# A change to a kernel

A Trainium2 kernel in raw Bass for eight cores. Each change is traced through the code before it is run; then its result is given, and at the end why.

## The inputs

From the reference program:

~~~python
kernel_name = 'mk_adaln_d1_jaxref_1024_5a232f'
~~~

The reference program's inputs, by name, type and shape, before any split over the cores:

~~~text
L0_attn_x: float32 [8, 4096, 1024]
L0_attn_norm1_w: float32 [1024]
L0_attn_norm1_b: float32 [1024]
L0_attn_wq: float32 [1024, 1024]
L0_attn_bq: float32 [1024]
L0_attn_wk: float32 [1024, 1024]
L0_attn_bk: float32 [1024]
L0_attn_wv: float32 [1024, 1024]
L0_attn_bv: float32 [1024]
L0_attn_wg: float32 [1024, 1024]
L0_attn_bg: float32 [1024]
L0_attn_wo: float32 [1024, 1024]
L0_attn_bo: float32 [1024]
L0_attn_gn_w: float32 [1024]
L0_attn_gn_b: float32 [1024]
L0_attn_norm2_w: float32 [1024]
L0_attn_norm2_b: float32 [1024]
L0_attn_w_in: float32 [1024, 5460]
L0_attn_b_in: float32 [5460]
L0_attn_w_out: float32 [2730, 1024]
L0_attn_b_out: float32 [1024]
L0_ffn_gamma1: float32 [1024]
L0_ffn_Wq: float32 [1024, 1024]
L0_ffn_bq: float32 [1024]
L0_ffn_Wdown: float32 [1024, 64]
L0_ffn_bdown: float32 [64]
L0_ffn_Wup: float32 [64, 2048]
L0_ffn_bup: float32 [2048]
L0_ffn_Wo: float32 [1024, 1024]
L0_ffn_bo: float32 [1024]
L0_ffn_gamma2: float32 [1024]
L0_ffn_Wg: float32 [1024, 8]
L0_ffn_bg: float32 [8]
L0_ffn_We: float32 [8, 1024, 1024]
L0_c: float32 [8, 1024]
L0_wmod: float32 [1024, 6144]
~~~

## The kernel

This version passes the check below. Parts that the changes do not touch are left out, as marked.

~~~python
import contextlib
import numpy as np
import concourse.bass as bass
import concourse.mybir as mybir
from concourse.bass_utils import run_bass_kernel_spmd
F32 = mybir.dt.float32
BF16 = mybir.dt.bfloat16
AF = mybir.ActivationFunctionType
ALU = mybir.AluOpType
AXL = mybir.AxisListType
D = 1024
NCH = 8
H = 16
HD = 64
T = 4096
TT = 256
NT = T // TT
CB = 128
NHID = 2730
NPD = 2816
NPC = 22
EPS1 = 1e-5
EPSR = 1e-6
# ... lines 24 to 52 left out
    wu, wg = w_in[:, :NHID], w_in[:, NHID:]
# ... lines 54 to 69 left out
        self.engine = engine
        return self
    def go(self, ins, name):
        ins.then_inc(self.sems[name], 1)
        self.count[name] = self.count.get(name, 0) + 1
        self.name = name
# ... lines 76 to 80 left out
def build(nc):
# ... lines 82 to 86 left out
    W_h = {k: din(k, [D, D]) for k in ("wq", "wk", "wv", "wg", "wo")}
    winp_h = din("winp", [D, 2 * NPD])
    woutp_h = din("woutp", [NPD, D])
    fWq_h = din("fWq", [D, D])
    fWdown_h = din("fWdown", [D, HD])
    fWup_h = din("fWup", [HD, 3 * D])
    fWo_h = din("fWo", [D, D])
    fWg_h = din("fWg", [D, 8])
    fWe_h = din("fWe", [8, D, D])
# ... lines 96 to 110 left out
    xf_s = dsc("xf_s", [T, D])
    MODS = ("sa", "A", "ga", "sb", "B", "gb")
    mod_s = dsc("mod_s", [6, 128, D])
    class Semaphores(dict):
        part = "s"
        def __missing__(self, name):
            self[name] = nc.alloc_semaphore(name=self.part + "_" + name)
            return self[name]
    S = Semaphores()
    dve_turn, act_turn, pool_turn = InTurn(S), InTurn(S), InTurn(S)
    def next_part(name):
        nc.clear_and_free_semaphores(list(S.values()))
        nc.all_engine_barrier()
        S.clear()
        S.part = name
        for turn in (dve_turn, act_turn, pool_turn):
            turn.count.clear()
    big = contextlib.ExitStack()
    def sb(name, shape, dt, stack):
        return stack.enter_context(nc.sbuf_tensor(name, list(shape), dt))
    NSUB = T // 128
    identb = sb("identb", [128, 128], BF16, big)
# ... lines 133 to 135 left out
    browA = sb("browA", [128, D], BF16, big)
    browB = sb("browB", [64, D], BF16, big)
# ... lines 138 to 147 stand in the diff
    GBLK = sb("GBLK", [128, 8], F32, wst)
    mods = {k: sb("mod_" + k, [128, D], F32, wst) for k in ("sa", "A")}
# ... lines 150 to 167 left out
    def s_sync(e):
# ... lines 169 to 175 left out
        for k in FMV:
            e.dma_start(out=fm(k)[:], in_=fmv_h[k]).then_inc(S["small"], 16)
# ... lines 178 to 185 left out
        e.wait_ge(S["modst"], 16 * 4)
# ... lines 187 to 193 stand in the diff
            e.dma_start(out=dst[:], in_=src).then_inc(S["w_ld"], 16)
        e.wait_ge(S["w_ld"], 16 * 9)
    def s_act(e):
        do = act_turn.on(e)
        e.wait_ge(S["cvec"], 16)
        do(e.activation(out=siluc[:], in_=c_sb[:], func=AF.Silu), "siluc")
        for s in range(3):
            strip_load(e, s, 4, 8, "stripA")
        for s in range(12):
            e.wait_ge(S["mod_mm"], s + 1)
            k = MODS[s // 2]
            do.go(e.activation(out=mods[k][:, 512 * (s % 2):512 * (s % 2 + 1)], in_=pb[s % 4][:],
                               func=AF.Identity,
                               bias=np.float32(1.0 if k in ("A", "B") else 0.0)), "modE")
# ... lines 208 to 210 left out
        do = dve_turn.on(e)
        e.wait_ge(S["siluc"], 1)
        do(e.tensor_copy(out=crep[:].rearrange("p (k m) -> p k m", m=128),
                         in_=siluc[:].unsqueeze(2).broadcast_to([128, 8, 128])), "crep")
# ... lines 215 to 227 left out
        do(e.tensor_scalar_mul(out=fm("bq")[:], in0=fm("bq")[:], scalar1=0.125), "va")
        do(e.tensor_scalar_mul(out=fm("f_bq")[:], in0=fm("f_bq")[:], scalar1=0.125), "va")
# ... lines 230 to 262 left out
    hrs = [sb("r_hrs%d" % i, [128, D], BF16, p1s) for i in range(2)]
    xnT = [sb("r_xnT%d" % i, [128, NCH * TT], BF16, p1s) for i in range(2)]
    qf, kf, gf = ([sb("r_%s%d" % (k, i), [128, NCH * TT], BF16, p1s) for i in range(2)]
                  for k in ("qf", "kf", "gf"))
    vt = [sb("r_vt%d" % i, [128, D], BF16, p1s) for i in range(3)]
# ... lines 268 to 272 left out
    sqb = sb("r_sqb", [128, D], F32, p1s)
    gnb = sb("r_gnb", [128, D], BF16, p1s)
    wf = sb("r_wf", [128, D], BF16, p1s)
    bst = sb("r_bst", [128, 12], F32, p1s)
# ... lines 277 to 283 stand in the diff
    sub_ok = lambda n: 0 <= n < NSUB
    tile_ok = lambda tau: 0 <= tau < NT
    ring_of, ring_wo, places = [], [], 0
    for s in SLOTS:
        tau, k = tiled(s)
        if tile_ok(tau):
# ... lines 290 to 302 stand in the diff
            if sub_ok(n):
# ... lines 304 to 312 left out
        for i in range(NH):
            e.wait_ge(S["xbst%d" % i], 16 * (NSUB // NH))
    def p1_pe(e):
# ... lines 316 to 337 left out
        def norm_transposes(tau):
            s = 2 * tau - 3
            for b in range(2):
                if b == 0 and sub_ok(s - 2):
                    e.wait_ge(S["gTE"], 8 * (s - 1))
# ... lines 343 to 352 left out
                tr.then_inc(S["xT"], 1)
        def project_fm(tau, key, base, groups):
            xv = tv(xnT[tau % 2])
            e.wait_ge(S["xTE"], 8 * (tau + 1))
            for j in groups:
                bank = ring_bank(("pE", 28 * tau + base + j + 1))
                for kc in range(NCH):
                    mm = e.matmul(bank[:, 0:TT], wv_[key][:, kc, 128 * j:128 * (j + 1)], xv[:, kc, :],
                                  start=(kc == 0), stop=(kc == NCH - 1))
                mm.then_inc(S["pj"], 1)
        def project_v(tau):
            xv = tv(xnT[tau % 2])
            for i in range(4):
                b, hf = i // 2, i % 2
                bank = ring_bank(("pE", 28 * tau + 16 + i + 1))
                for kc in range(NCH):
                    e.matmul(bank[:, 0:512], xv[:, kc, 128 * b:128 * (b + 1)],
                             wv_["wv"][:, kc, 512 * hf:512 * (hf + 1)], start=(kc == 0), stop=False)
# ... lines 371 to 377 stand in the diff
                tr = e.transpose(pb[4][:].bitcast(BF16)[:, 128 * j:128 * (j + 1)],
                                 tv(kf[s // 2 % 2])[:, j, 128 * (s % 2):128 * (s % 2 + 1)], identb[:])
            tr.then_inc(S["kT"], 1)
        def output(n):
            w = wf[:].rearrange("p (c t) -> p c t", t=128)
            e.wait_ge(S["gt"], n + 1)
            for hf in range(2):
# ... lines 385 to 388 left out
                e.matmul(bank[:, 0:512], sel_rows("bo"), bias_rows("bo", hf),
                         start=False, stop=True).then_inc(S["wo"], 1)
        def gate_transposes(n):
# ... lines 392 to 398 stand in the diff
            tr.then_inc(S["gT"], 1)
        def retention(s):
            v = vt[s % 3][:]
            e.wait_ge(S["sp"], 4 * s + 4)
            e.wait_ge(S["qt"], s + 1)
# ... lines 404 to 407 left out
            for j in range(NCH):
# ... lines 409 to 415 left out
                                  start=False, stop=(hh == 1))
# ... lines 417 to 423 stand in the diff
                    mm = e.matmul(pb[4][64 * hh:64 * (hh + 1), 64 * j:64 * (j + 1)], Kd[:, o:o + 64],
                                  v[:, o:o + 64], start=True, stop=True, tile_position=(0, 64 * hh))
            mm.then_inc(S["GU"], 1)
        e.wait_ge(S["zero"], 1)
        for s in SLOTS:
# ... lines 429 to 436 left out
            if sub_ok(s):
# ... lines 438 to 450 stand in the diff
                retention(s)
    def p1_act(e):
        do = act_turn.on(e)
        pe_group = {}
        def evict(out, n, func, **kw):
            g = pe_group["n"] = pe_group.get("n", 0) + 1
            e.wait_ge(S["pj"], g)
            bank = pb[2 + ring_of[g - 1] % 2]
            do.go(e.activation(out=out, in_=bank[:, 0:n], func=func, **kw), "pE")
# ... lines 460 to 465 stand in the diff
                var = m.rearrange("p (a b) -> p a b", b=2)[:, :, 1]
                if sub_ok(n + 1):
# ... lines 468 to 472 left out
            if sub_ok(n):
                do(e.activation(out=sm1[:], in_=m[:, 0:1], func=AF.Copy, scale=m[:, 1:2]), "aa")
                do(e.activation(out=sm1[:], in_=sm1[:], func=AF.Copy, scale=np.float32(-1.0)), "aa")
                if n >= 2:
# ... lines 477 to 520 stand in the diff
                for hh in range(2):
# ... lines 522 to 525 left out
            for j in range(NCH):
                if tile_ok(tau):
                    if k == 0:
                        evict(tv(kf[p])[:, j, :], TT, AF.Identity, bias=fm("bk")[:, j:j + 1])
                    else:
# ... lines 531 to 547 stand in the diff
        do(e.memset(mv[:], 1.0), "va")
        do(e.memset(Gbd[:], 0.0), "zero")
        def masked(s, half):
            for hh in range(2):
                o = 128 * (8 * hh + 4 * half)
                e.wait_ge(S["St"], 4 * s + 2 * half + 2)
                do.go(e.tensor_tensor(out=spt[:, o:o + 512], in0=pb[hh][:], in1=DTc[:, o:o + 512],
                                      op=ALU.mult), "sp")
        for s in SLOTS:
            n = s - 1
            if sub_ok(n):
# ... lines 559 to 563 left out
                e.wait_ge(S["GU"], n + 1)
# ... lines 565 to 570 left out
            if sub_ok(n):
# ... lines 572 to 576 left out
                e.wait_ge(S["gq"], 2 * n + 2)
# ... lines 578 to 639 left out
            if sub_ok(n):
                for hf in range(2):
                    e.wait_ge(S["wo"], 2 * n + hf + 1)
# ... lines 643 to 646 left out
            if sub_ok(n):
# ... lines 648 to 650 left out
                                  in_=xs[n % 2][:, 512 * hf:512 * (hf + 1)]), "va")
# ... lines 652 to 659 stand in the diff
    p1s.close()
# ... lines 661 to 669 stand in the diff
    nr2 = [sb("nr2_%d" % i, [128, D], BF16, p2s) for i in range(4)]
# ... lines 671 to 675 left out
    bst2 = sb("bst2", [128, 12], F32, p2s)
# ... lines 677 to 683 stand in the diff
    def p2_sync(e):
# ... lines 685 to 712 left out
# ... lines 713 to 724 stand in the diff
                if f == 0:
                    e.wait_ge(S["nrm"], 4 * (t + 1))
                if 4 * t + f >= 2:
                    e.wait_ge(S["xTE"], 2 * (4 * t + f - 1))
# ... lines 729 to 733 left out
                tr.then_inc(S["xT"], 1)
        def output(t, i):
            n = 4 * t + i
            if i == 0:
                e.wait_ge(S["sv"], NPC * (t + 1))
            if n == 0:
                e.wait_ge(S["wout"], 16)
            for hf in range(2):
# ... lines 742 to 747 left out
                e.matmul(bank[:, 0:512], sel_rows("b_out"), bias_rows("b_out", hf),
                         start=False, stop=True).then_inc(S["wo"], 1)
        norm_transposes(0, range(4))
        for t in range(NT2):
            e.wait_ge(S["xTE"], 8 * (t + 1))
# ... lines 753 to 765 stand in the diff
# ... lines 766 to 771 left out
    def p2_act(e):
        do = act_turn.on(e)
# ... lines 774 to 780 left out
        def norm_out(t):
            if t:
                e.wait_ge(S["uv"], 2 * NPC * t)
            for f in range(4):
                e.wait_ge(S["xT"], 4 * t + f + 1)
                for c in range(2):
                    ch = 2 * f + c
                    do.go(e.activation(out=xt2v[:, ch, :],
                                       in_=pb[4 + f % 2][:].bitcast(BF16)[:, 512 * c:512 * (c + 1)],
                                       func=AF.Identity, scale=fm("w2")[:, ch:ch + 1],
                                       bias=fm("b2")[:, ch:ch + 1]), "xTE")
        rstd(0)
        norm_out(0)
        for t in range(NT2):
            for j in range(NPC):
                m = NPC * t + j
                e.wait_ge(S["uv"], 2 * m + 1)
                if m >= 2:
                    e.wait_ge(S["sv"], m - 1)
                do.go(e.activation(out=su2[m % 2][:], in_=pb[2 * (j % 2)][:, 0:TT2], func=AF.Silu,
                                   bias=fm("cuv")[:, 2 * j:2 * j + 1]), "su")
# ... lines 802 to 805 left out
    def p2_dve(e):
        do = dve_turn.on(e)
# ... lines 808 to 827 left out
        for t in range(NT2):
            if t:
                e.wait_ge(S["wo"], 8 * t)
            for j in range(NPC):
                m = NPC * t + j
                e.wait_ge(S["uv"], 2 * m + 2)
# ... lines 834 to 841 left out
            for h in range(8 * t, 8 * t + 8):
# ... lines 843 to 846 left out
                e.wait_ge(S["wo"], h + 1)
# ... lines 848 to 851 left out
    with nc.Block() as blk:
# ... lines 853 to 856 left out
        blk.tensor(p2_pe)
# ... lines 858 to 886 stand in the diff
    ln3 = sb("ln3", [128, 8], F32, p3s)
    rstd3 = sb("rstd3", [128, 4], F32, p3s)
# ... lines 889 to 938 stand in the diff
                for kc in range(NCH):
# ... lines 940 to 947 stand in the diff
                    mm = e.matmul(pb[2 + n % 2][:, 0:TT], wqv[:, kc, 128 * j:128 * (j + 1)],
                                  hv[:, kc, :], start=(kc == 0), stop=(kc == NCH - 1))
                mm.then_inc(S["pj3"], 1)
                n += 1
                for kind in range(3):
                    e.wait_ge(S["pE3"], max(n - 1, 33 * tau + 1))
                    e.matmul(pb[2 + n % 2][:, 0:TT],
                             fWu_sb[:, D * kind + 128 * j:D * kind + 128 * (j + 1)], z_bf[:],
                             start=True, stop=True).then_inc(S["pj3"], 1)
                    n += 1
        def value_transposes(tau):
# ... lines 959 to 969 stand in the diff
# ... lines 970 to 983 left out
        def values(s):
# ... lines 985 to 991 stand in the diff
                vo = 128 * (8 * (s % 2) + g)
                for par in range(2):
                    for sw in range(2):
                        vc, pc = vo + 64 * (par ^ sw), 64 * (8 * par + g) + 32 * sw
                        for q4 in range(4):
                            rows = slice(32 * q4, 32 * (q4 + 1))
                            mm = e.matmul(pb[4 + q4][64 * par:64 * (par + 1), 32 * g:32 * (g + 1)],
                                          v[rows, vc:vc + 64], p[rows, pc:pc + 32],
                                          start=(sw == 0), stop=(sw == 1),
                                          tile_position=(32 * q4, 64 * par))
# ... lines 1002 to 1055 stand in the diff
                                   scale=np.float32(0.125), bias=fm("f_bq")[:, j:j + 1]), "pE3")
                n += 1
                for kind in range(3):
                    e.wait_ge(S["pj3"], n + 1)
                    dst = vv3[:, :, j] if kind == 2 else kv3[:, :, kind, j]
                    do.go(e.activation(out=dst, in_=quads(pb[2 + n % 2]), func=AF.Identity,
                                       bias=fm("f_bup")[:, 8 * kind + j:8 * kind + j + 1]), "pE3")
                    n += 1
        def values_out(tau):
            if tau >= 2:
                e.wait_ge(S["O3"], 8 * (tau - 1))
            for b in range(2):
                e.wait_ge(S["vT3"], 2 * tau + b + 1)
                do.go(e.activation(out=VT[tau % 2][:, D * b:D * (b + 1)],
                                   in_=pb[4 + 3 * b][:].bitcast(BF16)[:, 0:D], func=AF.Copy), "vTE3")
# ... lines 1071 to 1092 stand in the diff
                do(e.activation(out=rho3[:, i:i + 1], in_=ln3[:, i:i + 1], func=AF.Exp,
# ... lines 1094 to 1103 stand in the diff
                                bias=np.float32(EPS1)), "aa")
                do.go(e.activation(out=rstd3[:, i:i + 1], in_=ln3[:, 4 + i:5 + i], func=AF.Exp,
                                   scale=np.float32(-0.5)), "rs3")
    def p3_dve(e):
        do = dve_turn.on(e)
        e.wait_ge(S["k3"], 16 * 4)
# ... lines 1110 to 1116 stand in the diff
                    e.wait_ge(S["O3"], 4 * n + 4)
# ... lines 1118 to 1120 left out
            if 0 <= s < NSUB:
# ... lines 1122 to 1127 left out
                do(e.reduce_max(out=smx[:, 0:16], in_=Smv, axis=AXL.X), "va")
# ... lines 1129 to 1152 stand in the diff
                e.wait_ge(S["exp3"], s + 1)
                do(e.reduce_sum(out=smx[:, 16:32], in_=Smv, axis=AXL.X), "va")
                do(e.reciprocal(out=smx[:, 32:48], in_=smx[:, 16:32]), "va")
                do(e.tensor_tensor(out=Pmv, in0=Smv,
                                   in1=smx[:, 32:48].unsqueeze(2).broadcast_to([128, 16, 64]),
# ... lines 1158 to 1166 stand in the diff
                    do(e.bn_stats(out=bst[:, 6 * hf:6 * (hf + 1)],
# ... lines 1168 to 1186 stand in the diff
        blk.vector(p3_dve)
        blk.scalar(p3_act)
        blk.tensor(p3_pe)
# ... lines 1190 to 1197 stand in the diff
    x14 = [sb("x14_%d" % i, [128, D], F32, p4s) for i in range(2)]
# ... lines 1199 to 1205 left out
    g4 = sb("g4", [128, 16], F32, p4s)
# ... lines 1207 to 1213 stand in the diff
        e.dma_start(out=bgrep[:], in_=fbgrep_h).then_inc(S["k4"], 16)
# ... lines 1215 to 1288 left out
        do = act_turn.on(e)
# ... lines 1290 to 1316 left out
        do = dve_turn.on(e)
# ... lines 1318 to 1349 left out
        do = pool_turn.on(e)
# ... lines 1351 to 1387 left out
        wq=g("L0_attn_wq"), wk=g("L0_attn_wk"), wv=g("L0_attn_wv"),
        wg=g("L0_attn_wg"), wo=g("L0_attn_wo"),
        winp=wp, woutp=woutp,
# ... lines 1391 to 1418 left out
~~~

## The check

Each version is built for the chip and then run in the instruction-level simulator with its race detector on. The run must end, and the outputs must be finite and agree with the reference within bounds. A version can fail by a data race, a semaphore race, a deadlock, NaN or inf, wrong values, a read of memory that it has not written, or a refusal by the build. The simulator fills memory that was never written with NaN and refuses most reads of bytes that still belong to an earlier tile.

## Change 1, to the kernel above

~~~diff
--- before.py
+++ after.py
@@ -138,10 +138,15 @@
     brows = {"bv": (browA, 0), "bo": (browA, 64), "b_out": (browB, 0)}
     sel_rows = lambda k: onesel[brows[k][1]:brows[k][1] + 64, :]
     bias_rows = lambda k, hf: brows[k][0][brows[k][1]:brows[k][1] + 64, 512 * hf:512 * (hf + 1)]
+    wbig = sb("wbig", [128, 4 * NCH * D], BF16, big)
+    region = [wbig[:, NCH * D * i:NCH * D * (i + 1)] for i in range(4)]
+    ahead = {k: nc.alloc_semaphore(name="ahead_" + k) for k in
+             ["w3"] + ["winp%d" % i for i in range(11)]}
     pb = [big.enter_context(nc.psum_tensor(f"pb{i}", [128, 512], F32)) for i in range(8)]
     fm = lambda k: fmt[k]
     wst = contextlib.ExitStack()
-    wsb = {k: sb("w_" + k, [128, NCH * D], BF16, wst) for k in W_h}
+    wsb = {k: region[i] for i, k in enumerate(("wq", "wk", "wv", "wg"))}
+    wsb["wo"] = sb("w_wo", [128, NCH * D], BF16, wst)[:]
     DTc = sb("sb_DTc", [128, H * 128], BF16, wst)
     GROWc = sb("sb_GROWc", [128, 8 * 128], BF16, wst)
     GCOLW = sb("sb_GCOLW", [128, D], BF16, wst)
@@ -187,7 +192,7 @@
         e.wait_ge(S["small"], 16 * (2 + len(FMV)))
     def s_pool(e):
         for k in ("wq", "wk", "wv", "wg", "wo"):
-            e.dma_start(out=wsb[k][:].rearrange("p (c n) -> p c n", n=D),
+            e.dma_start(out=wsb[k].rearrange("p (c n) -> p c n", n=D),
                         in_=W_h[k].rearrange("(c p) n -> p c n", p=128)).then_inc(S["w_ld"], 16)
         for dst, src in ((DTc, cons_h["DTc"]), (GROWc, cons_h["GROWc"]), (GCOLW, cons_h["GCOLWc"]),
                          (identb, cons_h["identc"])):
@@ -277,7 +282,7 @@
     mv = sb("r_mv", [128, 2 * 4], F32, p1s)
     sm1 = sb("r_sm1", [128, 1], F32, p1s)
     gst = sb("r_gst", [128, 6 * 16], F32, p1s)
-    wv_ = {k: wsb[k][:].rearrange("p (c n) -> p c n", n=D) for k in wsb}
+    wv_ = {k: wsb[k].rearrange("p (c n) -> p c n", n=D) for k in wsb}
     tv = lambda t: t[:].rearrange("p (c t) -> p c t", t=TT)
     SLOTS = range(-7, NSUB + 3)
     tiled = lambda s: (s // 2 + 1, s % 2)
@@ -290,13 +295,12 @@
             n = 8 if k == 0 else 4
             ring_of += range(places, places + n)
             places += n
-        for hf in range(2):
-            if tile_ok(tau):
-                ring_of += range(places, places + 4)
-                places += 4
-            if hf == 0 and sub_ok(s - 2):
-                ring_wo += range(places, places + 2)
-                places += 2
+        if tile_ok(tau):
+            ring_of += range(places, places + 8)
+            places += 8
+        if sub_ok(s - 2):
+            ring_wo += range(places, places + 2)
+            places += 2
     def p1_sync(e):
         for s in SLOTS:
             n = s + 7
@@ -371,7 +375,7 @@
                 e.matmul(bank[:, 0:512], sel_rows("bv"), bias_rows("bv", hf),
                          start=False, stop=True).then_inc(S["pj"], 1)
         def key_transposes(s):
-            e.wait_ge(S["xTE"], 8 * min((s + 1) // 2 + 1, NT))
+            e.wait_ge(S["xTE"], 8 * min((s + 2) // 2 + 1, NT))
             if s:
                 e.wait_ge(S["G"], s)
             for j in range(NCH):
@@ -392,7 +396,7 @@
             e.wait_ge(S["gn"], n + 1)
             if n:
                 e.wait_ge(S["gTE"], 8 * n)
-            e.wait_ge(S["xTE"], 8 * min(n // 2 + 2, NT))
+            e.wait_ge(S["xTE"], 8 * min(n // 2 + 3, NT))
             for c in range(NCH):
                 tr = e.transpose(pb[5][:].bitcast(BF16)[:, 128 * c:128 * (c + 1)],
                                  gnb[:, 128 * c:128 * (c + 1)], identb[:])
@@ -417,7 +421,7 @@
                 if j % 4 == 3:
                     mm.then_inc(S["I"], 1)
             e.wait_ge(S["kd"], s + 1)
-            e.wait_ge(S["xTE"], 8 * min((s + 1) // 2 + 1, NT))
+            e.wait_ge(S["xTE"], 8 * min((s + 3) // 2 + 1, NT))
             for j in range(NCH):
                 for hh in range(2):
                     o = 128 * j + 64 * hh
@@ -438,13 +442,11 @@
                 key_transposes(s)
                 scores(s, 1)
             if tile_ok(tau):
-                project_fm(tau, *(("wk", 8) if k == 0 else ("wg", 20)), range(4))
+                project_fm(tau, *(("wk", 8) if k == 0 else ("wg", 20)), range(NCH))
             if k == 1 and tile_ok(tau + 1):
                 norm_transposes(tau + 1)
             if sub_ok(s - 2):
                 output(s - 2)
-            if tile_ok(tau):
-                project_fm(tau, *(("wk", 8) if k == 0 else ("wg", 20)), range(4, NCH))
             if sub_ok(s - 1):
                 gate_transposes(s - 1)
             if sub_ok(s):
@@ -460,6 +462,34 @@
         for s in SLOTS:
             tau, k = tiled(s)
             p = tau % 2
+            if tile_ok(tau) and tau >= 2:
+                if k == 0:
+                    e.wait_ge(S["St"], 8 * (tau - 1))
+                    e.wait_ge(S["qt"], 2 * (tau - 1))
+                    e.wait_ge(S["kT"], 2 * (tau - 1))
+                else:
+                    e.wait_ge(S["GU"], 2 * tau - 1)
+            for j in range(NCH):
+                if tile_ok(tau) and k == 0:
+                    evict(tv(qf[p])[:, j, :], TT, AF.Identity, scale=np.float32(0.125),
+                          bias=fm("bq")[:, j:j + 1])
+                if tile_ok(tau) and k == 1 and j % 2 == 1:
+                    i = j // 2
+                    evict(vt[(2 * tau + i // 2) % 3][:, 512 * (i % 2):512 * (i % 2 + 1)], 512, AF.Copy)
+                n = s - 1
+                if sub_ok(n) and j == 3:
+                    if n:
+                        e.wait_ge(S["gn"], n)
+                    for hf in range(2):
+                        e.wait_ge(S["gs"], 2 * n + hf + 1)
+                        do.go(e.activation(out=sqb[:, 512 * hf:512 * (hf + 1)], in_=pb[6 + hf][:],
+                                           func=AF.Square), "gq")
+                if sub_ok(n) and j == 6:
+                    e.wait_ge(S["gv"], n + 1)
+                    do(e.activation(out=gst[:, 48:64], in_=gst[:, 48:64], func=AF.Ln,
+                                    bias=np.float32(EPS1)), "aa")
+                    do.go(e.activation(out=gst[:, 64:80], in_=gst[:, 48:64], func=AF.Exp,
+                                       scale=np.float32(-0.5)), "gr")
             n = s + 4
             m = mv[:, 4 * ((s - 1) % 2):4 * ((s - 1) % 2 + 1)]
             if sub_ok(n) or sub_ok(n + 1):
@@ -477,44 +507,6 @@
                     e.wait_ge(S["xT"], 2 * (n // 2))
                 do(e.activation(out=hrs[n % 2][:], in_=hs[n % NH][:], func=AF.Identity,
                                 scale=m[:, 1:2], bias=sm1[:]), "n2")
-            if tile_ok(tau) and tau >= 2:
-                if k == 0:
-                    e.wait_ge(S["St"], 8 * (tau - 1))
-                    e.wait_ge(S["qt"], 2 * (tau - 1))
-                    e.wait_ge(S["kT"], 2 * (tau - 1))
-                else:
-                    e.wait_ge(S["GU"], 2 * tau - 1)
-            for j in range(NCH):
-                if tile_ok(tau) and k == 0:
-                    evict(tv(qf[p])[:, j, :], TT, AF.Identity, scale=np.float32(0.125),
-                          bias=fm("bq")[:, j:j + 1])
-                if tile_ok(tau) and k == 1 and j % 2 == 1:
-                    i = j // 2
-                    evict(vt[(2 * tau + i // 2) % 3][:, 512 * (i % 2):512 * (i % 2 + 1)], 512, AF.Copy)
-                n = s - 2
-                if sub_ok(n):
-                    if j == 0:
-                        e.wait_ge(S["gT"], n + 1)
-                        if n:
-                            e.wait_ge(S["wo"], 2 * n)
-                    do.go(e.activation(out=wf[:, 128 * j:128 * (j + 1)],
-                                       in_=pb[5][:].bitcast(BF16)[:, 128 * j:128 * (j + 1)],
-                                       func=AF.Identity, scale=fm("gnw")[:, j:j + 1],
-                                       bias=fm("gnb")[:, j:j + 1]), "gTE")
-                n = s - 1
-                if sub_ok(n) and j == 3:
-                    if n:
-                        e.wait_ge(S["gn"], n)
-                    for hf in range(2):
-                        e.wait_ge(S["gs"], 2 * n + hf + 1)
-                        do.go(e.activation(out=sqb[:, 512 * hf:512 * (hf + 1)], in_=pb[6 + hf][:],
-                                           func=AF.Square), "gq")
-                if sub_ok(n) and j == 6:
-                    e.wait_ge(S["gv"], n + 1)
-                    do(e.activation(out=gst[:, 48:64], in_=gst[:, 48:64], func=AF.Ln,
-                                    bias=np.float32(EPS1)), "aa")
-                    do.go(e.activation(out=gst[:, 64:80], in_=gst[:, 48:64], func=AF.Exp,
-                                       scale=np.float32(-0.5)), "gr")
             n = s - 1
             if sub_ok(n) and n + 1 < NSUB:
                 e.wait_ge(S["G"], n + 1)
@@ -531,17 +523,27 @@
                         if j == 0 and tau >= 2:
                             e.wait_ge(S["gt"], 2 * (tau - 1))
                         evict(tv(gf[p])[:, j, :], TT, AF.Silu, bias=fm("bg")[:, j:j + 1])
-                if j == 3 and k == 1 and tile_ok(tau + 1):
-                    xv = tv(xnT[(tau + 1) % 2])
-                    if tau >= 1:
-                        e.wait_ge(S["pj"], 28 * tau)
-                    for b in range(2):
-                        e.wait_ge(S["xT"], 2 * (tau + 1) + b + 1)
-                        for c in range(4):
-                            do.go(e.activation(out=xv[:, 4 * b + c, :],
-                                               in_=pb[5 - b][:].bitcast(BF16)[:, 256 * c:256 * (c + 1)],
-                                               func=AF.Identity, scale=fm("w1")[:, 4 * b + c:4 * b + c + 1],
-                                               bias=fm("b1")[:, 4 * b + c:4 * b + c + 1]), "xTE")
+            if k == 1 and tile_ok(tau + 1):
+                xv = tv(xnT[(tau + 1) % 2])
+                if tau >= 1:
+                    e.wait_ge(S["pj"], 28 * tau)
+                for b in range(2):
+                    e.wait_ge(S["xT"], 2 * (tau + 1) + b + 1)
+                    for c in range(4):
+                        do.go(e.activation(out=xv[:, 4 * b + c, :],
+                                           in_=pb[5 - b][:].bitcast(BF16)[:, 256 * c:256 * (c + 1)],
+                                           func=AF.Identity, scale=fm("w1")[:, 4 * b + c:4 * b + c + 1],
+                                           bias=fm("b1")[:, 4 * b + c:4 * b + c + 1]), "xTE")
+            n = s - 1
+            if sub_ok(n):
+                e.wait_ge(S["gT"], n + 1)
+                if n:
+                    e.wait_ge(S["wo"], 2 * n)
+                for c in range(NCH):
+                    do.go(e.activation(out=wf[:, 128 * c:128 * (c + 1)],
+                                       in_=pb[5][:].bitcast(BF16)[:, 128 * c:128 * (c + 1)],
+                                       func=AF.Identity, scale=fm("gnw")[:, c:c + 1],
+                                       bias=fm("gnb")[:, c:c + 1]), "gTE")
     def p1_dve(e):
         do = dve_turn.on(e)
         do(e.memset(G[:], 0.0), "va")
@@ -652,8 +654,15 @@
                 if n >= 2:
                     e.wait_ge(S["rs"], n - 1)
                 do(e.bn_aggr(out=m[:, 2:4], in_=bst[:]), "vx")
+    def p1_pool(e):
+        for i in range(8):
+            e.wait_ge(S["pj"], 28 * (NT - 1) + (8, 16, 20, 28)[i // 2])
+            e.dma_start(out=wbig[:, 4096 * i:4096 * (i + 1)].rearrange("p (c n) -> p c n", n=512),
+                        in_=winp_h[:, 512 * i:512 * (i + 1)].rearrange("(c p) n -> p c n", p=128),
+                        ).then_inc(ahead["winp%d" % i], 16)
     with nc.Block() as blk:
         blk.sync(p1_sync)
+        blk.gpsimd(p1_pool)
         blk.vector(p1_dve)
         blk.scalar(p1_act)
         blk.tensor(p1_pe)
@@ -661,9 +670,12 @@
     wst.close()
     next_part("f")
     p2s = contextlib.ExitStack()
+    fWq_sb, fWo_sb = region[0], region[1]
+    fWu_sb = wbig[0:HD, 2 * NCH * D:2 * NCH * D + 3 * D]
+    fWd_sb = wbig[:, 2 * NCH * D + 3 * D:2 * NCH * D + 3 * D + NCH * HD]
     TT2 = 512
     NT2 = T // TT2
-    winp_sb = sb("winp_sb", [128, NCH * 2 * NPD], BF16, p2s)
+    wtail = sb("wtail", [128, 3 * 4096], BF16, p2s)
     wout_sb = sb("wout_sb", [128, NPC * D], BF16, p2s)
     garep = sb("garep", [128, D], F32, p2s)
     xb2 = [sb("xb2_%d" % i, [128, D], F32, p2s) for i in range(4)]
@@ -677,7 +689,9 @@
     mv2 = sb("mv2", [128, 8], F32, p2s)
     ln2 = sb("ln2", [128, 4], F32, p2s)
     rs2 = sb("rs2", [128, 4], F32, p2s)
-    winv = winp_sb[:].rearrange("p (c n) -> p c n", n=2 * NPD)
+    strips = [wbig[:, 4096 * i:4096 * (i + 1)] for i in range(8)]
+    strips += [wtail[:, 4096 * i:4096 * (i + 1)] for i in range(3)]
+    strips = [w.rearrange("p (c n) -> p c n", n=512) for w in strips]
     woutv = wout_sb[:].rearrange("p (c n) -> p c n", n=D)
     xt2v = xt2[:].rearrange("p (c t) -> p c t", t=TT2)
     sv3 = s_bf[:].rearrange("p (c t) -> p c t", t=TT2)
@@ -713,12 +727,17 @@
         for i in range(3):
             e.wait_ge(S["x1st%d" % i], 16 * len(range(i, 2 * NSUB, 3)))
     def p2_pool(e):
-        for i in range(11):
-            e.dma_start(out=winv[:, :, 512 * i:512 * (i + 1)],
+        for i in range(8, 11):
+            e.dma_start(out=strips[i],
                         in_=winp_h[:, 512 * i:512 * (i + 1)].rearrange("(c p) n -> p c n", p=128),
-                        ).then_inc(S["winp%d" % i], 16)
+                        ).then_inc(ahead["winp%d" % i], 16)
         e.dma_start(out=woutv, in_=woutp_h.rearrange("(c p) n -> p c n", p=128)).then_inc(S["wout"], 16)
         e.wait_ge(S["wout"], 16)
+        e.wait_ge(S["uv"], 2 * NPC * NT2)
+        for dst, src, n in ((fWq_sb, fWq_h, D), (fWd_sb, fWdown_h, HD), (fWo_sb, fWo_h, D)):
+            e.dma_start(out=dst.rearrange("p (c n) -> p c n", n=n),
+                        in_=src.rearrange("(c p) n -> p c n", p=128)).then_inc(ahead["w3"], 16)
+        e.dma_start(out=fWu_sb, in_=fWup_h).then_inc(ahead["w3"], 16)
     def p2_pe(e):
         def norm_transposes(t, fills):
             for f in fills:
@@ -753,13 +772,13 @@
             for j in range(NPC):
                 m = NPC * t + j
                 if t == 0:
-                    e.wait_ge(S["winp%d" % (j // 2)], 16)
+                    e.wait_ge(ahead["winp%d" % (j // 2)], 16)
                 for ug in range(2):
                     if m >= 2:
                         e.wait_ge(S["su" if ug == 0 else "sv"], m - 1)
                     for kc in range(NCH):
                         mm = e.matmul(pb[2 * (j % 2) + ug][:, 0:TT2],
-                                      winv[:, kc, 256 * j + 128 * ug:256 * j + 128 * (ug + 1)],
+                                      strips[j // 2][:, kc, 256 * (j % 2) + 128 * ug:256 * (j % 2) + 128 * (ug + 1)],
                                       xt2v[:, kc, :], start=(kc == 0), stop=(kc == NCH - 1))
                     mm.then_inc(S["uv"], 1)
             if t + 1 < NT2:
@@ -858,29 +877,25 @@
     p2s.close()
     next_part("h")
     wes = contextlib.ExitStack()
-    we_sb = [sb("we_sb%d" % x, [128, NCH * D], BF16, wes) for x in range(2)]
+    we_sb = [region[3], sb("we_sb1", [128, NCH * D], BF16, wes)[:]]
     p3s = contextlib.ExitStack()
-    fWq_sb = sb("fWq_sb", [128, NCH * D], BF16, p3s)
-    fWd_sb = sb("fWd_sb", [128, NCH * HD], BF16, p3s)
-    fWu_sb = sb("fWu_sb", [HD, 3 * D], BF16, p3s)
-    fWo_sb = sb("fWo_sb", [128, NCH * D], BF16, p3s)
     Brep = sb("Brep", [128, D], F32, p3s)
     sbrep = sb("sbrep", [128, D], F32, p3s)
     borep = sb("borep", [128, D], F32, p3s)
     qmask = sb("qmask", [128, 64], F32, p3s)
     x1b = [sb("x1b%d" % i, [128, D], F32, p3s) for i in range(3)]
-    hbs = [sb("hb%d" % i, [128, D], F32, p3s) for i in range(7)]
+    hbs = [sb("hb%d" % i, [128, D], F32, p3s) for i in range(8)]
     hrs = [sb("hr%d" % i, [128, D], BF16, p3s) for i in range(4)]
     hnT = [sb("hnT%d" % i, [128, NCH * TT], BF16, p3s) for i in range(2)]
     Qs = [sb("Qs%d" % i, [128, NCH * TT], BF16, p3s) for i in range(2)]
     Kc = [sb("Kc%d" % i, [128, 2 * NCH * TT], BF16, p3s) for i in range(2)]
-    Vf = sb("Vf", [128, NCH * TT], BF16, p3s)
+    Vf = [sb("Vf%d" % i, [128, NCH * TT], BF16, p3s) for i in range(2)]
     VT = [sb("VT%d" % i, [128, NCH * TT], BF16, p3s) for i in range(2)]
     z_bf = sb("z_bf", [HD, TT], BF16, p3s)
     Sm = sb("Sm", [128, D], F32, p3s)
     Pm = sb("Pm", [128, D], BF16, p3s)
-    PT = [sb("PT%d" % i, [128, D], BF16, p3s) for i in range(2)]
-    Of = [sb("Of%d" % i, [128, D], BF16, p3s) for i in range(2)]
+    spare = [wbig[:, 19968 + D * i:19968 + D * (i + 1)] for i in range(4)]
+    PT, Of = spare[0:2], spare[2:4]
     sq_junk = sb("sq_junk", [128, D], BF16, p3s)
     bst = sb("bst", [128, 12], F32, p3s)
     mv = sb("mv", [128, 4 * 2], F32, p3s)
@@ -889,50 +904,55 @@
     ssq3 = sb("ssq3", [128, 4], F32, p3s)
     rho3 = sb("rho3", [128, 4], F32, p3s)
     smx = sb("smx", [128, 48], F32, p3s)
-    wqv = fWq_sb[:].rearrange("p (c n) -> p c n", n=D)
-    wdv = fWd_sb[:].rearrange("p (c n) -> p c n", n=HD)
-    wov = fWo_sb[:].rearrange("p (c n) -> p c n", n=D)
+    wqv = fWq_sb.rearrange("p (c n) -> p c n", n=D)
+    wdv = fWd_sb.rearrange("p (c n) -> p c n", n=HD)
+    wov = fWo_sb.rearrange("p (c n) -> p c n", n=D)
     Smv = Sm[:].rearrange("p (g c) -> p g c", c=64)
     Pmv = Pm[:].rearrange("p (g c) -> p g c", c=64)
-    SLOTS = range(-6, NSUB + 1)
+    SLOTS = range(-7, NSUB + 1)
     tiled = lambda s: (s // 2 + 1, s % 2)
     def p3_sync(e):
         e.dma_start(out=borep[:], in_=fborep_h).then_inc(S["k3"], 16)
         e.dma_start(out=qmask[:], in_=cons_h["qmaskc"]).then_inc(S["k3"], 16)
         e.dma_start(out=Brep[:], in_=mod_s[4]).then_inc(S["k3"], 16)
         e.dma_start(out=sbrep[:], in_=mod_s[3]).then_inc(S["k3"], 16)
-        for s in SLOTS:
-            n = s + 6
+        for s in range(-7, NSUB + 2):
+            tau, k = tiled(s)
+            if 0 <= tau < NT:
+                e.wait_ge(S["pj3"], 33 * tau + 17 * k + 3)
+            n = s + 7
             if n < NSUB:
                 if n >= 3:
                     e.wait_ge(S["h3"], n - 2)
                 e.dma_start(out=x1b[n % 3][:], in_=x1_s[128 * n:128 * (n + 1), :],
                             ).then_inc(S["x13_%d" % (n % 3)], 16)
-            if s >= 1:
-                n = s - 1
+            if s >= 2:
+                n = s - 2
                 e.wait_ge(S["xf3"], 2 * n + 2)
-                e.dma_start(out=xf_s[128 * n:128 * (n + 1), :], in_=hbs[n % 7][:],
-                            ).then_inc(S["xf3st%d" % (n % 7)], 16)
-        for i in range(7):
-            e.wait_ge(S["xf3st%d" % i], 16 * len(range(i, NSUB, 7)))
+                e.dma_start(out=xf_s[128 * n:128 * (n + 1), :], in_=hbs[n % 8][:],
+                            ).then_inc(S["xf3st%d" % (n % 8)], 16)
+        for i in range(8):
+            e.wait_ge(S["xf3st%d" % i], 16 * (NSUB // 8))
     def p3_pe(e):
         def head_transposes(tau):
+            s = 2 * tau - 3
             for b in range(2):
-                if tau:
-                    e.wait_ge(S["vTE3"], 2 * tau)
+                if s >= 1:
+                    e.wait_ge(S["OE3"], 4 * s)
+                    e.wait_ge(S["vTE3"], 2 * (s // 2 + 1))
                 for c in range(4):
                     for k in range(2):
-                        s = 2 * tau + k
+                        n = 2 * tau + k
                         if b + c == 0:
-                            e.wait_ge(S["hr3"], s + 1)
+                            e.wait_ge(S["hr3"], n + 1)
                         tr = e.transpose(
                             pb[4 + 3 * b][:].bitcast(BF16)[:, 256 * c + 128 * k:256 * c + 128 * (k + 1)],
-                            hrs[s % 4][:, 128 * (4 * b + c):128 * (4 * b + c + 1)], identb[:])
+                            hrs[n % 4][:, 128 * (4 * b + c):128 * (4 * b + c + 1)], identb[:])
                 tr.then_inc(S["hT3"], 1)
-        def project(tau, k):
+        def project(tau, k, part):
             hv = hnT[tau % 2][:].rearrange("p (c t) -> p c t", t=TT)
             n = 33 * tau + 17 * k
-            if k == 0:
+            if part == 0 and k == 0:
                 e.wait_ge(S["hTE3"], 8 * (tau + 1))
                 if n:
                     e.wait_ge(S["pE3"], n - 1)
@@ -940,8 +960,8 @@
                     mm = e.matmul(pb[2 + n % 2][0:HD, 0:TT], wdv[:, kc, :], hv[:, kc, :],
                                   start=(kc == 0), stop=(kc == NCH - 1))
                 mm.then_inc(S["pj3"], 1)
-                n += 1
-            for j in range(4 * k, 4 * k + 4):
+            n += 1 - k + 8 * part
+            for j in range(4 * k + 2 * part, 4 * k + 2 * part + 2):
                 if n >= 2:
                     e.wait_ge(S["pE3"], n - 1)
                 for kc in range(NCH):
@@ -959,11 +979,11 @@
             e.wait_ge(S["pE3"], 33 * (tau + 1))
             e.wait_ge(S["hTE3"], 8 * (tau + 1))
             if tau:
-                e.wait_ge(S["OE3"], 8 * tau)
+                e.wait_ge(S["OE3"], 4 * 2 * tau)
             for b in range(2):
                 for g in range(8):
                     tr = e.transpose(pb[4 + 3 * b][:].bitcast(BF16)[:, 128 * g:128 * (g + 1)],
-                                     Vf[:, 128 * (8 * b + g):128 * (8 * b + g + 1)], identb[:])
+                                     Vf[tau % 2][:, 128 * (8 * b + g):128 * (8 * b + g + 1)], identb[:])
                 tr.then_inc(S["vT3"], 1)
         def scores(s):
             q, kk = Qs[s // 2 % 2], Kc[s // 2 % 2]
@@ -985,7 +1005,7 @@
             v, p = VT[s // 2 % 2], PT[s % 2]
             e.wait_ge(S["vTE3"], 2 * (s // 2 + 1))
             e.wait_ge(S["PT3"], s + 1)
-            e.wait_ge(S["hTE3"], 8 * min(s // 2 + 2, NT))
+            e.wait_ge(S["hTE3"], 8 * min((s + 3) // 2 + 1, NT))
             if s:
                 e.wait_ge(S["xf3"], 2 * s)
             for g in range(8):
@@ -1002,54 +1022,57 @@
                             if g == 7 and par + sw == 2:
                                 mm.then_inc(S["O3"], 1)
         def output(s):
-            o = Of[s % 2][:].rearrange("p (j t) -> p j t", t=128)
+            o = Of[s % 2].rearrange("p (j t) -> p j t", t=128)
             e.wait_ge(S["OE3"], 4 * s + 4)
             for hf in range(2):
                 for j in range(NCH):
                     mm = e.matmul(pb[5 + hf][:, 0:512], o[:, j, :], wov[:, j, 512 * hf:512 * (hf + 1)],
                                   start=(j == 0), stop=(j == NCH - 1))
                 mm.then_inc(S["wo3"], 1)
-        e.wait_ge(S["w3"], 16 * 4)
+        e.wait_ge(ahead["w3"], 16 * 4)
         for s in SLOTS:
             tau, k = tiled(s)
+            if s >= 1:
+                values(s - 1)
             if 0 <= s < NSUB:
                 scores(s)
+            if 0 <= tau < NT:
+                project(tau, k, 0)
             if 0 <= s < NSUB and k == 0:
                 value_transposes(s // 2)
+            if k == 1 and 0 <= tau + 1 < NT:
+                head_transposes(tau + 1)
             if s >= 1:
                 output(s - 1)
             if 0 <= tau < NT:
-                if k == 0:
-                    head_transposes(tau)
-                project(tau, k)
-            if 0 <= s < NSUB:
-                values(s)
+                project(tau, k, 1)
     def p3_act(e):
         do = act_turn.on(e)
-        def head_out(tau, b):
+        def head_out(tau):
             hv = hnT[tau % 2][:].rearrange("p (c t) -> p c t", t=TT)
-            e.wait_ge(S["hT3"], 2 * tau + b + 1)
-            if tau >= 2 and b == 0:
+            if tau >= 2:
                 e.wait_ge(S["pj3"], 33 * (tau - 1))
-            for c in range(4):
-                do.go(e.activation(out=hv[:, 4 * b + c, :],
-                                   in_=pb[4 + 3 * b][:].bitcast(BF16)[:, 256 * c:256 * (c + 1)],
-                                   func=AF.Copy, scale=fm("gamma1")[:, 4 * b + c:4 * b + c + 1]), "hTE3")
-        def project_out(tau, k):
+            for b in range(2):
+                e.wait_ge(S["hT3"], 2 * tau + b + 1)
+                for c in range(4):
+                    do.go(e.activation(out=hv[:, 4 * b + c, :],
+                                       in_=pb[4 + 3 * b][:].bitcast(BF16)[:, 256 * c:256 * (c + 1)],
+                                       func=AF.Copy, scale=fm("gamma1")[:, 4 * b + c:4 * b + c + 1]),
+                          "hTE3")
+        def project_out(tau, k, part):
             qv3 = Qs[tau % 2][:].rearrange("p (q j t) -> p q j t", t=4, j=NCH)
             kv3 = Kc[tau % 2][:].rearrange("p (q s j t) -> p q s j t", s=2, t=4, j=NCH)
-            vv3 = Vf[:].rearrange("p (q j t) -> p q j t", t=4, j=NCH)
+            vv3 = Vf[tau % 2][:].rearrange("p (q j t) -> p q j t", t=4, j=NCH)
             n = 33 * tau + 17 * k
-            if k == 0:
+            if k == 0 and part == 0:
                 e.wait_ge(S["pj3"], n + 1)
                 do.go(e.activation(out=z_bf[:], in_=pb[2 + n % 2][0:HD, 0:TT], func=AF.Identity,
                                    bias=fbdown[:]), "pE3")
-                n += 1
                 if tau >= 2:
                     e.wait_ge(S["S3"], 4 * (tau - 1))
-            if tau and k == 0:
-                e.wait_ge(S["vT3"], 2 * tau)
-            for j in range(4 * k, 4 * k + 4):
+                    e.wait_ge(S["vT3"], 2 * (tau - 1))
+            n += 1 - k + 8 * part
+            for j in range(4 * k + 2 * part, 4 * k + 2 * part + 2):
                 e.wait_ge(S["pj3"], n + 1)
                 quads = lambda bank: bank[:, 0:TT].rearrange("p (q t) -> p q t", t=4)
                 do.go(e.activation(out=qv3[:, :, j], in_=quads(pb[2 + n % 2]), func=AF.Identity,
@@ -1071,22 +1094,22 @@
         for s in SLOTS:
             tau, k = tiled(s)
             proj = 0 <= tau < NT
+            if proj:
+                project_out(tau, k, 0)
             if 0 <= s < NSUB and k == 0:
                 values_out(s // 2)
-            if proj and k == 0:
-                head_out(tau, 0)
+            if k == 1 and 0 <= tau + 1 < NT:
+                head_out(tau + 1)
             if 0 <= s < NSUB:
                 e.wait_ge(S["sub3"], s + 1)
                 do.go(e.activation(out=Sm[:], in_=Sm[:], func=AF.Exp), "exp3")
             if proj:
-                if k == 0:
-                    head_out(tau, 1)
-                project_out(tau, k)
-            if 0 <= s + 4 < NSUB:
-                n = s + 4
+                project_out(tau, k, 1)
+            if 0 <= s + 5 < NSUB:
+                n = s + 5
                 i = n % 4
                 e.wait_ge(S["h3"], n + 1)
-                do(e.activation(out=sq_junk[:], in_=hbs[n % 7][:], func=AF.Square,
+                do(e.activation(out=sq_junk[:], in_=hbs[n % 8][:], func=AF.Square,
                                 accum_out=ssq3[:, i:i + 1]), "aa")
                 do(e.activation(out=ln3[:, i:i + 1], in_=ssq3[:, i:i + 1], func=AF.Ln,
                                 scale=np.float32(INVD), bias=np.float32(EPSR)), "aa")
@@ -1094,10 +1117,10 @@
                                 scale=np.float32(-0.5)), "aa")
                 if n >= 4:
                     e.wait_ge(S["hT3"], 2 * ((n - 4) // 2 + 1))
-                do.go(e.activation(out=hrs[i][:], in_=hbs[n % 7][:], func=AF.Copy,
+                do.go(e.activation(out=hrs[i][:], in_=hbs[n % 8][:], func=AF.Copy,
                                    scale=rho3[:, i:i + 1]), "hr3")
-            if 0 <= s + 5 < NSUB:
-                n = s + 5
+            if 0 <= s + 6 < NSUB:
+                n = s + 6
                 i = n % 4
                 e.wait_ge(S["bn3"], n + 1)
                 do(e.activation(out=ln3[:, 4 + i:5 + i], in_=mv[:, 2 * i + 1:2 * i + 2], func=AF.Ln,
@@ -1110,7 +1133,7 @@
         for s in SLOTS:
             if s >= 1:
                 n = s - 1
-                ov = Of[n % 2][:].rearrange("p (j g q t) -> p g q j t", g=8, q=4, t=4)
+                ov = Of[n % 2].rearrange("p (j g q t) -> p g q j t", g=8, q=4, t=4)
                 if n >= 2:
                     e.wait_ge(S["wo3"], 2 * (n - 1))
                 for q4 in range(4):
@@ -1129,24 +1152,16 @@
                 do(e.tensor_tensor(out=Smv, in0=Smv,
                                    in1=smx[:, 0:16].unsqueeze(2).broadcast_to([128, 16, 64]),
                                    op=ALU.subtract), "sub3")
-            if s >= 1:
-                n = s - 1
-                e.wait_ge(S["hb3"], n + 1)
-                for hf in range(2):
-                    e.wait_ge(S["wo3"], 2 * n + hf + 1)
-                    do.go(e.tensor_tensor(out=hbs[n % 7][:, 512 * hf:512 * (hf + 1)],
-                                          in0=pb[5 + hf][:, 0:512],
-                                          in1=hbs[n % 7][:, 512 * hf:512 * (hf + 1)], op=ALU.add), "xf3")
-            if 0 <= s + 4 < NSUB:
-                n = s + 4
+            if 0 <= s + 5 < NSUB:
+                n = s + 5
                 i = n % 4
                 e.wait_ge(S["rs3"], n + 1)
-                if n >= 7:
-                    e.wait_ge(S["xf3st%d" % (n % 7)], 16 * (n // 7))
-                do(e.scalar_tensor_tensor(out=hbs[n % 7][:], in0=x1b[n % 3][:],
+                if n >= 8:
+                    e.wait_ge(S["xf3st%d" % (n % 8)], 16 * (n // 8))
+                do(e.scalar_tensor_tensor(out=hbs[n % 8][:], in0=x1b[n % 3][:],
                                           scalar=mv[:, 2 * i:2 * i + 1], in1=Brep[:],
                                           op0=ALU.subtract, op1=ALU.mult), "va")
-                do(e.scalar_tensor_tensor(out=hbs[n % 7][:], in0=hbs[n % 7][:],
+                do(e.scalar_tensor_tensor(out=hbs[n % 8][:], in0=hbs[n % 8][:],
                                           scalar=rstd3[:, i:i + 1], in1=sbrep[:],
                                           op0=ALU.mult, op1=ALU.add), "h3")
             if 0 <= s < NSUB:
@@ -1158,9 +1173,17 @@
                                    op=ALU.mult), "va")
                 if s >= 2:
                     e.wait_ge(S["O3"], 4 * (s - 1))
-                do(e.transpose(out=PT[s % 2][:], in_=Pm[:]), "PT3")
-            if 0 <= s + 5 < NSUB:
-                n = s + 5
+                do(e.transpose(out=PT[s % 2], in_=Pm[:]), "PT3")
+            if s >= 1:
+                n = s - 1
+                e.wait_ge(S["hb3"], n + 1)
+                for hf in range(2):
+                    e.wait_ge(S["wo3"], 2 * n + hf + 1)
+                    do.go(e.tensor_tensor(out=hbs[n % 8][:, 512 * hf:512 * (hf + 1)],
+                                          in0=pb[5 + hf][:, 0:512],
+                                          in1=hbs[n % 8][:, 512 * hf:512 * (hf + 1)], op=ALU.add), "xf3")
+            if 0 <= s + 6 < NSUB:
+                n = s + 6
                 i = n % 4
                 e.wait_ge(S["x13_%d" % (n % 3)], 16 * (n // 3 + 1))
                 for hf in range(2):
@@ -1168,19 +1191,15 @@
                                   in_=x1b[n % 3][:, 512 * hf:512 * (hf + 1)]), "va")
                 do(e.bn_aggr(out=mv[:, 2 * i:2 * i + 2], in_=bst[:]), "bn3")
     def p3_pool(e):
-        for dst, src, n in ((fWq_sb, fWq_h, D), (fWd_sb, fWdown_h, HD), (fWo_sb, fWo_h, D)):
-            e.dma_start(out=dst[:].rearrange("p (c n) -> p c n", n=n),
-                        in_=src.rearrange("(c p) n -> p c n", p=128)).then_inc(S["w3"], 16)
-        e.dma_start(out=fWu_sb[:], in_=fWup_h).then_inc(S["w3"], 16)
-        for x in range(2):
-            e.dma_start(out=we_sb[x][:].rearrange("p (c n) -> p c n", n=D),
-                        in_=fWe_h[x].rearrange("(c p) n -> p c n", p=128)).then_inc(S["we%d" % x], 16)
         do = pool_turn.on(e)
         e.wait_ge(S["k3"], 16 * 4)
         for n in range(NSUB):
             e.wait_ge(S["hr3"], n + 1)
-            do.go(e.tensor_tensor(out=hbs[n % 7][:], in0=hbs[n % 7][:], in1=borep[:], op=ALU.add), "hb3")
-        e.wait_ge(S["w3"], 16 * 4)
+            do.go(e.tensor_tensor(out=hbs[n % 8][:], in0=hbs[n % 8][:], in1=borep[:], op=ALU.add), "hb3")
+            if n in (16, 20):
+                x = (n - 16) // 4
+                e.dma_start(out=we_sb[x].rearrange("p (c n) -> p c n", n=D),
+                            in_=fWe_h[x].rearrange("(c p) n -> p c n", p=128)).then_inc(S["we%d" % x], 16)
     with nc.Block() as blk:
         blk.sync(p3_sync)
         blk.gpsimd(p3_pool)
@@ -1190,8 +1209,9 @@
     p3s.close()
     p4s = contextlib.ExitStack()
     NM = T // 512
-    for x in range(2, 8):
-        we_sb.append(sb("we_sb%d" % x, [128, NCH * D], BF16, p4s))
+    we_sb += region[0:3]
+    for x in range(5, 8):
+        we_sb.append(sb("we_sb%d" % x, [128, NCH * D], BF16, p4s)[:])
     gbrep = sb("gbrep", [128, D], F32, p4s)
     bgrep = sb("bgrep", [128, 8], F32, p4s)
     accs = [sb("acc%d" % i, [128, 4 * D], F32, p4s) for i in range(2)]
@@ -1207,7 +1227,7 @@
     gates = [sb("gate%d" % i, [128, 32], F32, p4s) for i in range(2)]
     wgv = fWg_sb[:].rearrange("p (c n) -> p c n", n=8)
     lgv = lg[:].rearrange("p (i e) -> p i e", e=8)
-    wev = [w[:].rearrange("p (c n) -> p c n", n=D) for w in we_sb]
+    wev = [w.rearrange("p (c n) -> p c n", n=D) for w in we_sb]
     NG = 64
     PREP = 5
     def p4_sync(e):
~~~

### Trace

1. Hunks, in order.
- Setup: `wbig` (64 KiB per partition, stack `big`), four `region` views, 12 `ahead` semaphores. `wq,wk,wv,wg` become regions 0-3; `wo` is its own tile.
- `s_pool`, `wv_`: the `[:]` is dropped.
- Part 1 ring: q/v, then 8 places, then 2 for wo.
- Part 1 PE: three `xTE` waits; `project_fm` in one run of 8.
- Part 1 ACT: q/v evictions and gq/gr before the norm step; `xTE` after the loop; `gTE` for n = s-1.
- `p1_pool`: eight winp strips into `wbig`.
- Part 2: `strips`, `wtail`; w3 loads at the tail.
- Part 3: `we_sb[0]` = region 3; 8 `hbs`, 2 `Vf`; PT/Of in `wbig`; PE, ACT, DVE, sync and pool reordered.
- Part 4: `we_sb += region[0:3]`.

2. Can `p1_pool` overwrite live weights? It waits `pj` at 420 + (8,16,20,28)[i//2]. Strips 0-1 (elements 0-8191) are region 0 = wq. The group bases are 0 q, 8 k, 16 v, 20 g, so 428 means the last q group is done. The last strips wait for 448 = 28*16. The Trainium skill's TensorE page says matmuls complete in program order, so each count covers all earlier reads. These DMAs increment `ahead`, which `next_part` does not clear, and PE waits `ahead["winp%d"]` ≥ 16. Closed.

3. Strip indexing: old column 256j+128ug; new strip j//2, column 256(j%2)+128ug. j=21: strip 10, 256 → 5120+256 = 5376 = 256*21. Strips 8-10 lie in `wtail`. Closed.

4. w3 loads: pool waits `uv` ≥ 2*22*8 = 352, every read of the strips. Elements: fWq 0-8191, fWo 8192-16383, fWu 16384-19455 on 64 partitions, fWd 19456-19967, spare 19968-24063, region 3 from 24576. They are disjoint. PE waits `ahead["w3"]` ≥ 64. PT and Of are written by DVE before PE reads them (`PT3`, `OE3`). Closed.

5. Space in part 3, bytes per partition: wbig 65536, we_sb1 16384, three reps 12288, qmask 256, x1b 12288, hbs 32768, hrs 8192, hnT 8192, Qs 8192, Kc 16384, Vf 8192, VT 8192, z 512, Sm 4096, Pm 2048, junk 2048, small tiles 352: 205920. identb, browA and browB add 4352: 210272. About 208 KiB is usable (Trainium skill, SBUF page), leaving about 2,500 for lines 133-135 and the small vectors. Those sizes are left out; vectors of eight floats are 32 bytes each. It is tight, not shown to overflow. Part 2 (64+24 = 88 KiB, as before) and part 4 (128 KiB of weights, as before) do not grow.

6. Part 1, banks 4 and 5. At odd slot s, `norm_transposes((s+3)/2)` fills pb5 (b=0) and pb4 (b=1); its eviction brings `xTE` to 8((s+5)/2).
- `gate_transposes(s-1)` waits 8((s-1)//2+3). s=1: 24, this slot's tile 2. s=2: 0+3 → 24, the previous slot's. Right.
- `key_transposes(s)` precedes that slot's norm transposes. s=1: 8*(1+1)=16, made at slot -1. s=2: 24, made at slot 1. No future count is demanded.
- `retention(s)` follows them. s=1: 8*(2+1)=24; s=2: 24. Right.
- The last counts clip to 128.
- `norm_transposes` at s waits `gTE` 8(s-1), i.e. n = s-2, now evicted at ACT slot s-1.

7. Could the moved `gTE` spoil `wf`? At slot s it waits `gT` ≥ s and `wo` ≥ 2(s-1), so output(s-2), the last reader, is complete. PE issues output(s-2), then gate_transposes(s-1), both before retention; ACT evicts after xTE. Slot 1: n=0, gT ≥ 1, no wo wait. Slot 2: wo ≥ 2, from output(0) in slot 2. No cycle. The ring tables list the eight fm groups before the two wo places, which is the new PE order.

8. Does ACT's new order make a wait circle? gq(s-1) and gr now precede the norm step, so DVE must give `gs` and `gv` without this slot's norm results. The printed start of the DVE slot is n = s-1, `GU`, then `gq`; lines 559-576 and 578-639 are partly left out, so the place of the norm work relative to `gv` is not visible. The end of the slot waits `rs` ≥ n-1, after that. What is printed has no circle. `hrs` reuse: `xT` ≥ 2(n//2) with n=s+4; s=1: 4, tiles 0 and 1, transposed at slots -3 and -1. Closed on printed lines.

9. Part 3 project counts. Tile base 33tau. k=0 part 0: z plus 8 = 9; part 1: n += 1+8, start 9, 8 groups, 17. k=1: starts 17 and 25, ends 33. PE and ACT use one formula. Closed.

10. Part 3 banks 4-7. Slot s on PE: values(s-1), scores, part 0, value transposes (even) or head transposes (odd), output(s-1), part 1.
- values(s-1): s=1: `hTE3` 8*(1+1)=16, tiles 0,1, from slots -3,-1. s=2: 8*(2+1)=24, from slot 1. `xf3` 2(s-1) frees banks 5,6.
- value_transposes(0) at s=0 asks `hTE3` ≥ 8 and `pE3` ≥ 33, while head tile 1 sits in pb4/pb7 from slot -1. Is it overwritten? `project(1,0,0)` comes first in slot 0 and waits `hTE3` ≥ 16. Closed. At s=2, values(1) already waited 24.
- head_transposes(1) at slot -1 has no guard since s<1; `project(0,0,0)` at slot -2 waited `hTE3` ≥ 8. Closed.
- head_transposes(2) at slot 1: `OE3` ≥ 4, `vTE3` ≥ 2. Both are met by slot 1's DVE start and slot 0's ACT.
- output(s-1) waits `OE3` 4s before pb5/pb6.

11. Buffers. Vf[tau%2]: ACT waits `vT3` 2(tau-1), tiles to tau-2. Qs/Kc: `S3` 4(tau-1). VT: `O3` 8(tau-1). hnT: `pj3` 33(t-1). PT: `O3` 4(s-1). hrs: n=s+5, `hT3` 2((n-4)//2+1); s=1: 4, by slot -1. hbs: n=s+5 ≥ 8 waits the store of n-8=s-3, issued at sync slot s-1 after `xf3` from DVE slot s-2. The final wait is 16*4 for each of 8. All ordered.

12. Deadlock in part 3: sync slot s waits `pj3` 33tau+17k+3 before loading s+7. First case s=-2: needs 3 groups of tile 0, whose hr3(0..1) needs loads 0-1, done at slots -7,-6. DVE slot s needs load s+6 (sync slot s-1), which needs PE part 0 of slot s-1. `h3(s+5)` waits `rs3` from ACT slot s-1; ACT's hr3 waits h3 of DVE slot s, before DVE waits `exp3`, whose ACT work comes earlier. `xf3` waits output(s-1), before part 1. Every wait points backward. Last: s=32 runs values(31) and output(31); sync reaches 33 and stores 31.

13. Expert weights: region 3 is loaded at n=16 in part 3, long after strips 6-7 were read; regions 0-2 are reused only in part 4, after the part 3 block, as freed memory was before. List order 3, own, 0, 1, 2, own gives eight entries for `wev`.

14. Forecast. No fault follows from printed lines. The riskiest new access is value_transposes(0) over the unevicted head tile 1, closed by `e.wait_ge(S["hTE3"], 8 * (tau + 1))` in `project(1,0,0)`. The remaining risks are the hidden DVE order around `gv` (a deadlock) and the margin of about 2.5 KiB. The version is expected to pass.

Verdict before the run: it passes the check (chance of passing: 77 in 100).

### Result

The version passed the check. It also gave the right result on a Trainium2 chip.

## Why change 1 passed

A near version failed with a data race:

~~~text
PsumBankConflict: PSUM bank conflict (core 0): Activation READ(pb5) and the earlier PE WRITE(pb5) both use PSUM bank 5, partitions 0-31, and nothing orders them: the earlier instruction is PE instruction #696 and engine Activation is only synchronized with PE instructions through #680.
Prior Instruction I-5589 :  PE Matmult out=[dt.bfloat16@pb5_set+896:[[1024, 128], [1, 128]]] in=[dt.bfloat16@identb_set:[[128, 128], [1, 128]], dt.bfloat16@r_gnb_set+896:[[1024, 128], [1, 128]]] start_tensor_calc=True stop_tensor_calc=True is_transpose=True tile_size=(128, 128) tile_position=(0, 0)  update:S[r_gT]++1
[cut]
~~~

From that version to this one:

~~~diff
--- before.py
+++ after.py
@@ -376,5 +376,5 @@
                          start=False, stop=True).then_inc(S["pj"], 1)
         def key_transposes(s):
-            e.wait_ge(S["xTE"], 8 * min((s + 1) // 2 + 1, NT))
+            e.wait_ge(S["xTE"], 8 * min((s + 2) // 2 + 1, NT))
             if s:
                 e.wait_ge(S["G"], s)
@@ -397,5 +397,5 @@
             if n:
                 e.wait_ge(S["gTE"], 8 * n)
-            e.wait_ge(S["xTE"], 8 * min(n // 2 + 2, NT))
+            e.wait_ge(S["xTE"], 8 * min(n // 2 + 3, NT))
             for c in range(NCH):
                 tr = e.transpose(pb[5][:].bitcast(BF16)[:, 128 * c:128 * (c + 1)],
@@ -422,5 +422,5 @@
                     mm.then_inc(S["I"], 1)
             e.wait_ge(S["kd"], s + 1)
-            e.wait_ge(S["xTE"], 8 * min((s + 1) // 2 + 1, NT))
+            e.wait_ge(S["xTE"], 8 * min((s + 3) // 2 + 1, NT))
             for j in range(NCH):
                 for hh in range(2):
~~~

`norm_transposes` and `gate_transposes` share pb5. In slot 1, PE runs `norm_transposes(2)`, then `gate_transposes(0)`; `sub_ok(s - 2)` is false there, so no `output` stands between them. ACT empties tile 2 only after the slot's eight `gf` evictions; the tile's own eight evictions, four from pb5 and four from pb4, bring `xTE` to 24. The new `e.wait_ge(S["xTE"], 8 * min(n // 2 + 3, NT))` asks 24 at n = 0, so PE holds.

The near version asked `n // 2 + 2`, 16, a count reached with tile 1, transposed at slot -1. PE could then write `r_gnb` over pb5. The message names that write: PE #696, the last transpose (`update:S[r_gT]++1`), with ACT ordered only through #680. The cut message leaves out ACT's operand. It is likely the `xTE` read, since the `gTE` eviction waits for `gT`.

Before the change the same low count stood. The eviction then came at `j == 3`, and PE ran `project_fm(..., range(4, NCH))` before `gate_transposes`. On the two-bank ring the later groups likely needed evictions that ACT issued after `xTE` (`ring_bank` is not printed). The change moved both, so the count must carry the order. Code and message decide this. The Trainium skill's PSUM page says an ACT read and a TensorE write on one bank and quadrant collide if simultaneous. The near version on a chip: not run.

The trace in hindsight. The forecast was right. Step 6 decided it: it gives `gate_transposes(s-1)` 24 at s=1 and "this slot's tile 2", which recounts as 8*(0+3). It did not say that the removed second `project_fm` run had held this order, and step 14 put a part 3 access first instead. Step 8 rested on left-out DVE lines, and step 5 on unprinted sizes with about 2,500 bytes left for them; the pass settles both for this build: no deadlock around `gv` and no overflow.

To carry over. When a change moves matmul groups or an eviction between two users of one PSUM bank, recount the explicit semaphore wait of the second writer: the order may have come from the moved groups' ring waits.
